# A change to a kernel

A Trainium2 kernel in Tile for eight cores. Each change is traced through the code before it is run; then its result is given, and at the end why.

## The inputs

From the reference program:

~~~python
kernel_name = 'mk_early_fusion_d1_tok_img512_r4_4e34ba'
~~~

The reference program's inputs, by name, type and shape, before any split over the cores:

~~~text
x: bfloat16 [8, 518, 518, 3]
txt: bfloat16 [8, 77, 128]
L0_tok_conv_w: bfloat16 [16, 16, 15, 128]
L0_tok_conv_b: bfloat16 [128]
L0_tok_gamma: bfloat16 [128]
L0_tok_beta: bfloat16 [128]
L0_tok_dense_w: bfloat16 [128, 128]
L0_tok_dense_b: bfloat16 [128]
L0_attn_W_in: bfloat16 [128, 1536]
L0_attn_b_in: bfloat16 [1536]
L0_attn_W_out: bfloat16 [512, 128]
L0_attn_b_out: bfloat16 [128]
L0_ffn_pos_w: bfloat16 [128, 1, 3]
L0_ffn_pos_b: bfloat16 [128]
L0_ffn_qkv_w: bfloat16 [384, 128]
L0_ffn_qkv_b: bfloat16 [384]
L0_ffn_wo_w: bfloat16 [128, 128]
L0_ffn_wo_b: bfloat16 [128]
~~~

## The kernel

This version passes the check below.

~~~python
import concourse.tile as tile
from concourse import mybir
F32 = mybir.dt.float32
BF = mybir.dt.bfloat16
Op = mybir.AluOpType
AF = mybir.ActivationFunctionType
T = 1101
NT = 9
G = 9
BIG = 64.0
def input_shard_spec():
    return {
        "x": (("core_a", "core_b", "hbm"), None, None, None),
        "txt": (("core_a", "core_b", "hbm"), None, None),
    }
def kernel(tc, ins, outs):
    nc = tc.nc
    V, S, P, TE = nc.vector, nc.scalar, nc.gpsimd, nc.tensor
    out = outs[0]
    def nt(i):
        return 128 if i < 8 else T - 1024
    with tc.sbuf_pool(name="const", bufs=1) as cp:
        ident = cp.tile([128, 128], BF, name="ident")
        V.memset(ident[:], 1.0)
        P.affine_select(out=ident[:], in_=ident[:], compare_op=Op.is_equal, fill=0.0, base=0, pattern=[[-1, 128]], channel_multiplier=1)
        identB = cp.tile([128, 128], BF, name="identB")
        V.tensor_scalar(out=identB[:], in0=ident[:], scalar1=BIG, scalar2=None, op0=Op.mult)
        identC = cp.tile([128, 128], BF, name="identC")
        V.tensor_scalar(out=identC[:], in0=ident[:], scalar1=2 * BIG, scalar2=None, op0=Op.mult)
        tri = cp.tile([128, 128], BF, name="tri")
        V.memset(tri[:], 0.0)
        P.affine_select(out=tri[:], in_=tri[:], compare_op=Op.is_ge, fill=-30000.0, base=0, pattern=[[1, 128]], channel_multiplier=-1)
        ones_r = cp.tile([1, 128], BF, name="ones_r")
        V.memset(ones_r[:], 1.0)
        onesd = cp.tile([128, 1], BF, name="onesd")
        V.memset(onesd[:], 1.0 / 128)
        cent = cp.tile([128, 128], BF, name="cent")
        V.tensor_scalar(out=cent[:], in0=ident[:], scalar1=-1.0 / 128, scalar2=None, op0=Op.add)
        neghalf = cp.tile([128, 16], F32, name="neghalf")
        V.memset(neghalf[:], -0.5)
        biasA = cp.tile([128, 1], F32, name="biasA")
        V.memset(biasA[:], -BIG)
        biasC = cp.tile([128, 1], F32, name="biasC")
        V.memset(biasC[:], -2 * BIG)
        h2c = cp.tile([128, NT, 128], F32, name="h2c")
        x2T = cp.tile([128, 1112], BF, name="x2T")
        V.memset(x2T[:], 0.0)
        mine = cp.tile([128, NT, 128], BF, name="mine")
        V.memset(mine[:, 8, :], 0.0)
        win = cp.tile([128, 3, 8, 64], BF, name="win")
        for s in range(3):
            nc.scalar.dma_start(out=win[:, s], in_=ins["L0_attn_W_in"][:, :].rearrange("p (a s c) -> p s a c", s=3, c=64)[:, s])
        wout = cp.tile([128, 4, 128], BF, name="wout")
        nc.scalar.dma_start(out=wout[:], in_=ins["L0_attn_W_out"][:, :].rearrange("(j p) c -> p j c", p=128))
        bin4 = cp.tile([4, 3, 2, 64], BF, name="bin4")
        for s in range(3):
            nc.scalar.dma_start(out=bin4[:, s], in_=ins["L0_attn_b_in"][:].rearrange("(p a s d) -> p s a d", p=4, a=2, s=3)[:, s])
        bout = cp.tile([1, 128], BF, name="bout")
        nc.scalar.dma_start(out=bout[:], in_=ins["L0_attn_b_out"][:].unsqueeze(0))
        wd = cp.tile([128, 128], BF, name="wd")
        nc.scalar.dma_start(out=wd[:], in_=ins["L0_tok_dense_w"][:, :])
        rows = cp.tile([8, 128], BF, name="rows")
        vecs = ["L0_tok_conv_b", "L0_tok_gamma", "L0_tok_beta", "L0_ffn_pos_b"]
        for k, nme in enumerate(vecs):
            nc.scalar.dma_start(out=rows[k : k + 1, :], in_=ins[nme][:].unsqueeze(0))
        bd = cp.tile([1, 128], BF, name="bd")
        nc.scalar.dma_start(out=bd[:], in_=ins["L0_tok_dense_b"][:].unsqueeze(0))
        fqkv = cp.tile([128, 3, 128], BF, name="fqkv")
        nc.scalar.dma_start(out=fqkv[:], in_=ins["L0_ffn_qkv_w"][:, :].rearrange("(s o) c -> o s c", s=3))
        fb = cp.tile([1, 3, 128], BF, name="fb")
        nc.scalar.dma_start(out=fb[:].rearrange("p a b -> p (a b)"), in_=ins["L0_ffn_qkv_b"][:].unsqueeze(0))
        wo = cp.tile([128, 128], BF, name="wo")
        nc.scalar.dma_start(out=wo[:], in_=ins["L0_ffn_wo_w"][:, :])
        wob = cp.tile([1, 128], BF, name="wob")
        nc.scalar.dma_start(out=wob[:], in_=ins["L0_ffn_wo_b"][:].unsqueeze(0))
        pw = cp.tile([128, 3], BF, name="pw")
        nc.scalar.dma_start(out=pw[:], in_=ins["L0_ffn_pos_w"][:, :, :].rearrange("c a k -> c (a k)"))
        txt = cp.tile([77, 128], BF, name="txt")
        nc.scalar.dma_start(out=txt[:], in_=ins["txt"][0, :, :])
        colv = cp.tile([128, 4], F32, name="colv")
        colb = cp.tile([128, 4], BF, name="colb")
        c0b = cp.tile([128, 128], F32, name="c0b")
        c1b = cp.tile([128, 128], F32, name="c1b")
        c2b = cp.tile([128, 128], F32, name="c2b")
        Ac = cp.tile([128, 128], BF, name="Ac")
        qb = cp.tile([128, 3, 4], F32, name="qb")
        qbv = cp.tile([128, 4], BF, name="qbv")
        wp = cp.tile([128, 3, 2, 2, 4, 32], BF, name="wp")
        V.memset(wp[:], 0.0)
        wv = cp.tile([128, 3, 128], BF, name="wv")
        wT = cp.tile([128, 3, 128], BF, name="wT")
        woT = cp.tile([128, 128], BF, name="woT")
        qkb = cp.tile([128, 2, 2], F32, name="qkb")
        bvo = cp.tile([128, 1], BF, name="bvo")
        pwf = cp.tile([128, 3], F32, name="pwf")
        pwq = cp.tile([128, 3], F32, name="pwq")
        fbp = cp.tile([1, 2, 2, 4, 32], BF, name="fbp")
        V.memset(fbp[:], 0.0)
        wpu = cp.tile([128, 2, 2, 4, 32], BF, name="wpu")
        V.memset(wpu[:], 0.0)
        with tc.psum_pool(name="psA", bufs=2) as pa:
            def small(shape, dt=F32):
                return pa.tile(shape, dt, name="s", tag="s")
            p_ = small([128, 8], BF)
            TE.transpose(p_[:, 0:4], rows[0:4, :], ident[0:4, 0:4])
            V.tensor_copy(out=colv[:], in_=p_[:, 0:4])
            V.tensor_copy(out=colb[:], in_=p_[:, 0:4])
            A_ = cp.tile([128, 128], BF, name="A_")
            V.tensor_scalar(out=A_[:], in0=wd[:], scalar1=colv[:, 1:2], scalar2=None, op0=Op.mult)
            p_ = small([128, 128])
            TE.matmul(p_[:], lhsT=cent[:], rhs=A_[:], start=True, stop=True)
            V.tensor_copy(out=Ac[:], in_=p_[:])
            p_ = small([128, 128])
            TE.matmul(p_[:], lhsT=colb[:, 2:3].to_broadcast([128, 128]), rhs=wd[:], start=True, stop=False)
            TE.matmul(p_[:], lhsT=ones_r[:], rhs=bd[:], start=False, stop=True)
            V.tensor_copy(out=c0b[:], in_=p_[:])
            p_ = small([128, 3, 4], BF)
            for s in range(3):
                TE.transpose(p_[:, s, :], bin4[:, s].rearrange('p a d -> p (a d)'), ident[0:4, 0:4])
            V.tensor_copy(out=qb[:], in_=p_[:])
            V.tensor_copy(out=qbv[:], in_=p_[:, 2, :])
            p_ = small([128, 128])
            for j in range(4):
                TE.matmul(p_[:], lhsT=qbv[:, j : j + 1].to_broadcast([128, 128]), rhs=wout[:, j, :], start=(j == 0), stop=False)
            TE.matmul(p_[:], lhsT=ones_r[:], rhs=bout[:], start=False, stop=True)
            V.tensor_copy(out=c1b[:], in_=p_[:])
            p_ = small([128, 4, 128], BF)
            for s in range(3):
                TE.transpose(p_[:, s, :], fqkv[:, s, :], ident[:])
            TE.transpose(p_[:, 3, :], wo[:], ident[:])
            V.tensor_copy(out=wT[:], in_=p_[:, 0:3, :])
            V.tensor_copy(out=woT[:], in_=p_[:, 3, :])
            V.tensor_copy(out=pwf[:], in_=pw[:])
            V.tensor_scalar(out=pwf[:, 1:2], in0=pwf[:, 1:2], scalar1=1.0, scalar2=None, op0=Op.add)
            sc = 128.0 ** -0.5
            V.tensor_scalar(out=pwq[:], in0=pwf[:], scalar1=sc, scalar2=None, op0=Op.mult)
            for k in range(3):
                V.tensor_scalar(out=wv[:, k, :], in0=wT[:, 2, :], scalar1=pwf[:, k : k + 1], scalar2=None, op0=Op.mult)
                for qk in range(2):
                    V.tensor_scalar(
                        out=wp[:, k, qk].rearrange("p g h s -> p (g h) s")[:, :, 0:16],
                        in0=wT[:, qk, :].rearrange("p (h d) -> p h d", d=16),
                        scalar1=(pwq if qk == 0 else pwf)[:, k : k + 1], scalar2=None, op0=Op.mult)
            for qk in range(2):
                V.tensor_copy(out=wpu[:, qk].rearrange("p g h s -> p (g h) s")[:, :, 0:16], in_=wT[:, qk, :].rearrange("p (h d) -> p h d", d=16))
                V.tensor_copy(out=fbp[:, qk].rearrange("p g h s -> p (g h) s")[:, :, 0:16], in_=fb[:, qk, :].rearrange("p (h d) -> p h d", d=16))
            p_ = small([128, 5])
            for qk in range(2):
                for g in range(2):
                    o = p_[:, qk * 2 + g : qk * 2 + g + 1]
                    TE.matmul(o, lhsT=wpu[:, qk, g].rearrange("p h s -> p (h s)"), rhs=colb[:, 3:4], start=True, stop=False)
                    TE.matmul(o, lhsT=fbp[:, qk, g].rearrange("p h s -> p (h s)"), rhs=ones_r[:, 0:1], start=False, stop=True)
            TE.matmul(p_[:, 4:5], lhsT=wT[:, 2, :], rhs=colb[:, 3:4], start=True, stop=False)
            TE.matmul(p_[:, 4:5], lhsT=fb[:, 2, :], rhs=ones_r[:, 0:1], start=False, stop=True)
            V.tensor_scalar(out=qkb[:, 0, :], in0=p_[:, 0:2], scalar1=sc, scalar2=None, op0=Op.mult)
            V.tensor_copy(out=qkb[:, 1, :], in_=p_[:, 2:4])
            V.tensor_copy(out=bvo[:], in_=p_[:, 4:5])
            p_ = small([128, 128])
            TE.matmul(p_[:], lhsT=bvo[:].to_broadcast([128, 128]), rhs=woT[:], start=True, stop=False)
            TE.matmul(p_[:], lhsT=ones_r[:], rhs=wob[:], start=False, stop=True)
            V.tensor_copy(out=c2b[:], in_=p_[:])
            with tc.sbuf_pool(name="act1", bufs=1) as ap, tc.sbuf_pool(name="wk1", bufs=3) as wk:
                h = ap.tile([128, NT, 128], F32, name="h")
                r1 = ap.tile([128, NT, 128], F32, name="r1")
                with tc.sbuf_pool(name="conv", bufs=1) as vp, tc.sbuf_pool(name="convx", bufs=2) as xp:
                    ws = []
                    cw = ins["L0_tok_conv_w"]
                    for s in range(5):
                        w_ = vp.tile([54, 18, 128], BF, name=f"ws{s}")
                        (P if s % 2 else V).memset(w_[:], 0.0)
                        off, u0 = ((1, 1), (0, 1), (2, 1), (1, 0), (1, 2))[s]
                        for c in range(3):
                            (nc.sync, nc.gpsimd)[c % 2].dma_start(
                                out=w_[off * 3 + c : off * 3 + c + 46 : 3, u0 : u0 + 16, :],
                                in_=cw[:, :, s * 3 + c, :].rearrange("u v d -> v u d"))
                        ws.append(w_)
                    weff = vp.tile([54, 18, 128], BF, name="weff")
                    for lo, n in ((0, 12), (12, 6)):
                        pb = pa.tile([128, 12, 128], F32, name="big", tag="big")
                        for u in range(0, n, 4):
                            m = min(4, n - u)
                            for s in range(5):
                                TE.matmul(pb[0:54, u : u + m, :], lhsT=ident[0:54, 0:54], rhs=ws[s][:, lo + u : lo + u + m, :], start=(s == 0), stop=(s == 4))
                        S.copy(out=weff[:, lo : lo + n, :], in_=pb[0:54, 0:n, :])
                    XT = vp.tile([54, 32, 514], BF, name="XT")
                    V.memset(XT[:, :, 0:1], 0.0)
                    x = ins["x"]
                    for r in range(4):
                        xt = xp.tile([128, 1544], BF, name="xt")
                        V.memset(xt[:, 0:4], 0.0)
                        nc.sync.dma_start(out=xt[:, 3:1542], in_=x[0, r * 128 : (r + 1) * 128, 0:513, :].rearrange("h w c -> h (w c)"))
                        for g in range(4):
                            pt = small([54, 8, 128], BF)
                            for k in range(8):
                                b = 48 * (g * 8 + k)
                                TE.transpose(pt[:, k, :], xt[:, b : b + 54], ident[:])
                            (V.tensor_copy if g % 2 else S.copy)(out=XT[:, g * 8 : g * 8 + 8, 1 + r * 128 : 129 + r * 128], in_=pt[:])
                    xr = vp.tile([1, 1544], BF, name="xr")
                    V.memset(xr[:, 0:4], 0.0)
                    nc.sync.dma_start(out=xr[:, 3:1542], in_=x[0, 512:513, 0:513, :].rearrange("h w c -> h (w c)"))
                    pt = small([54, 32])
                    for k in range(32):
                        TE.matmul(pt[:, k : k + 1], lhsT=xr[:, 48 * k : 48 * k + 54], rhs=ones_r[:, 0:1], start=True, stop=True)
                    V.tensor_copy(out=XT[:, :, 513:514], in_=pt[:].unsqueeze(2))
                    yT = vp.tile([128, 1024], BF, name="yT")
                    sq = vp.tile([128, 1024], BF, name="sq")
                    for hf in range(2):
                        py = small([128, 512])
                        for u in range(18):
                            r0 = hf * 256 + u
                            rhs = XT[:, :, r0 : r0 + 241 : 16].rearrange("p w r -> p r w")
                            TE.matmul(py[:], lhsT=weff[:, u, :], rhs=rhs, start=(u == 0), stop=(u == 17))
                        S.activation(out=yT[:, hf * 512 : hf * 512 + 512], in_=py[:], func=AF.Identity, bias=colv[:, 0:1])
                        pc = small([128, 512])
                        TE.matmul(pc[:], lhsT=cent[:], rhs=yT[:, hf * 512 : hf * 512 + 512], start=True, stop=True)
                        S.activation(out=sq[:, hf * 512 : hf * 512 + 512], in_=pc[:], func=AF.Square)
                    pv = small([128, 8])
                    for i in range(8):
                        TE.matmul(pv[:, i : i + 1], lhsT=sq[:, i * 128 : i * 128 + 128], rhs=onesd[:], start=True, stop=True)
                    rs = vp.tile([128, 8], F32, name="rs")
                    V.tensor_scalar(out=rs[:], in0=pv[:], scalar1=1e-3, scalar2=None, op0=Op.add)
                    P.tensor_tensor(out=rs[:], in0=rs[:], in1=neghalf[:, 0:8], op=Op.pow)
                    for i in range(8):
                        ph = small([128, 128])
                        TE.matmul(ph[:], lhsT=yT[:, i * 128 : i * 128 + 128], rhs=Ac[:], start=True, stop=True)
                        V.scalar_tensor_tensor(out=h[:, i, :], in0=ph[:], scalar=rs[:, i : i + 1], in1=c0b[:], op0=Op.mult, op1=Op.add)
                    V.tensor_copy(out=h[0:77, 8, :], in_=txt[:])
                x1T = ap.tile([128, NT * 128], BF, name="x1T")
                V.memset(x1T[:, T:], 0.0)
                QT = ap.tile([128, 4, NT * 128], BF, name="QT")
                KT = ap.tile([128, 4, NT * 128], BF, name="KT")
                V1 = ap.tile([128, NT, 8, 65], BF, name="V1")
                V.memset(V1[:, :, :, 64:65], 1.0)
                def ln(src, n, dst):
                    st = wk.tile([128, 6], F32, name="st")
                    mv = wk.tile([128, 2], F32, name="mv")
                    rr = wk.tile([128, 1], F32, name="rr")
                    V.bn_stats(st[:n], src)
                    V.bn_aggr(mv[:n], st[:n])
                    V.tensor_scalar(out=rr[:n], in0=mv[:n, 1:2], scalar1=1e-5, scalar2=None, op0=Op.add)
                    P.tensor_tensor(out=rr[:n], in0=rr[:n], in1=neghalf[:n, 0:1], op=Op.pow)
                    V.tensor_scalar(out=dst, in0=src, scalar1=mv[:n, 0:1], scalar2=rr[:n, 0:1], op0=Op.subtract, op1=Op.mult)
                for i in range(NT):
                    n = nt(i)
                    x1 = wk.tile([128, 128], BF, name="x1")
                    ln(h[:n, i, :], n, x1[:n])
                    pt = small([128, 128], BF)
                    TE.transpose(pt[:, :n], x1[:n, :], ident[:n, :n])
                    V.tensor_copy(out=x1T[:, i * 128 : i * 128 + n], in_=pt[:, :n])
                    P.tensor_tensor(out=r1[:n, i, :], in0=h[:n, i, :], in1=x1[:n], op=Op.add)
                    P.tensor_tensor(out=r1[:n, i, :], in0=r1[:n, i, :], in1=c1b[:n], op=Op.add)
                for j in range(4):
                    for s, dst in ((0, QT), (1, KT)):
                        pb = pa.tile([128, 1536], F32, name="big", tag="big")
                        for c, n in ((0, 512), (512, 512), (1024, 128)):
                            TE.matmul(pb[:, c : c + n], lhsT=win[:, s, 2 * j : 2 * j + 2, :].rearrange('p a d -> p (a d)'), rhs=x1T[:, c : c + n], start=True, stop=True)
                        if s == 0:
                            S.activation(out=dst[:, j, :], in_=pb[:, 0:1152], func=AF.Identity, bias=qb[:, s, j : j + 1])
                        else:
                            V.tensor_scalar(out=dst[:, j, :], in0=pb[:, 0:1152], scalar1=qb[:, s, j : j + 1], scalar2=None, op0=Op.add)
                for i in range(NT):
                    n = nt(i)
                    pv = small([128, 8, 64])
                    TE.matmul(pv[:n], lhsT=x1T[:, i * 128 : i * 128 + n], rhs=win[:, 2], start=True, stop=True)
                    (V.tensor_copy if i % 2 else S.copy)(out=V1[:n, i, :, 0:64], in_=pv[:n])
                for i in range(NT):
                    n = nt(i)
                    hp = (8, 4, 4, 2, 2, 2, 1, 1, 1)[i]
                    on = wk.tile([128, 8, 64], BF, name="on")
                    for hg in range(2):
                        po = small([128, 4, 65])
                        m = min(hp, 4)
                        for h0 in range(0, 4, m):
                            pb = pa.tile([128, 12, 128], F32, name="big", tag="big")
                            for hh in range(m):
                                j, a = h0 + hh, hg
                                for kt in range(i + 1):
                                    o = pb[:, hh * (i + 1) + kt, 0:n]
                                    TE.matmul(o, lhsT=KT[64 * a : 64 * a + 64, j, kt * 128 : kt * 128 + 128], rhs=QT[64 * a : 64 * a + 64, j, i * 128 : i * 128 + n], start=True, stop=(kt < i))
                                    if kt == i:
                                        TE.matmul(o, lhsT=ident[:], rhs=tri[:, 0:n], start=False, stop=True)
                            nb = m * (i + 1)
                            pe = wk.tile([128, 12, 128], BF, name="pe")
                            S.activation(out=pe[:, 0:nb, 0:n], in_=pb[:, 0:nb, 0:n], func=AF.Exp, scale=0.125)
                            for hh in range(m):
                                hd = 2 * (h0 + hh) + hg
                                for kt in range(i + 1):
                                    kn = nt(kt)
                                    TE.matmul(po[:n, h0 + hh, :], lhsT=pe[:kn, hh * (i + 1) + kt, 0:n], rhs=V1[:kn, kt, hd, :], start=(kt == 0), stop=(kt == i))
                        rc = wk.tile([128, 4, 1], F32, name="rc")
                        V.reciprocal(out=rc[:n], in_=po[:n, :, 64:65])
                        V.tensor_tensor(out=on[:n].rearrange('p (j a) d -> p a j d', a=2)[:, hg], in0=po[:n, :, 0:64], in1=rc[:n].to_broadcast([n, 4, 64]), op=Op.mult)
                    pt = small([128, 4, 128], BF)
                    for j in range(4):
                        TE.transpose(pt[:, j, :n], on[:n, 2 * j : 2 * j + 2, :].rearrange('p a d -> p (a d)'), ident[:n, :n])
                    oT = wk.tile([128, 4, 128], BF, name="oT")
                    V.tensor_copy(out=oT[:, :, :n], in_=pt[:, :, :n])
                    pw_ = small([128, 128])
                    for j in range(4):
                        TE.matmul(pw_[:n], lhsT=oT[:, j, :n], rhs=wout[:, j, :], start=(j == 0), stop=(j == 3))
                    h2 = wk.tile([128, 128], F32, name="h2")
                    V.tensor_tensor(out=h2[:n], in0=pw_[:n], in1=r1[:n, i, :], op=Op.add)
                    P.tensor_tensor(out=h2c[:n, i, :], in0=h2[:n], in1=c2b[:n], op=Op.add)
                    x2 = wk.tile([128, 128], BF, name="x2")
                    ln(h2[:n], n, x2[:n])
                    pt = small([128, 128], BF)
                    TE.transpose(pt[:, :n], x2[:n, :], ident[:n, :n])
                    V.tensor_copy(out=x2T[:, 1 + i * 128 : 1 + i * 128 + n], in_=pt[:, :n])
            QT2 = cp.tile([128, 8, 1104], BF, name="QT2")
            P.memset(QT2[:], 0.0)
            KT2 = cp.tile([128, 2, G, 123], BF, name="KT2")
            V2 = cp.tile([128, G, 8, 17], BF, name="V2")
            V.memset(V2[:, :, :, 16:17], 1.0)
            for g in range(2):
                pb = pa.tile([128, 1536], F32, name="big", tag="big")
                for c, n in ((0, 512), (512, 512), (1024, 77)):
                    for k in range(3):
                        TE.matmul(pb[:, c : c + n], lhsT=wp[:, k, 0, g].rearrange("p h s -> p (h s)"), rhs=x2T[:, c + k : c + k + n], start=(k == 0), stop=(k == 2))
                for hh in range(4):
                    sl = slice(32 * hh, 32 * hh + 16)
                    if hh % 2:
                        S.activation(out=QT2[sl, g * 4 + hh, 0:T], in_=pb[sl, 0:T], func=AF.Identity, bias=qkb[sl, 0, g : g + 1])
                    else:
                        V.tensor_scalar(out=QT2[sl, g * 4 + hh, 0:T], in0=pb[sl, 0:T], scalar1=qkb[sl, 0, g : g + 1], scalar2=None, op0=Op.add)
                pb = pa.tile([128, 3, 512], F32, name="big", tag="big")
                for c in range(G):
                    for k in range(3):
                        TE.matmul(pb[:, c // 3, (c % 3) * 123 : (c % 3) * 123 + 123], lhsT=wp[:, k, 1, g].rearrange("p h s -> p (h s)"),
                                  rhs=x2T[:, c + k : c + k + 9 * 122 + 1 : 9], start=(k == 0), stop=(k == 2))
                V.tensor_scalar(out=KT2[:, g].rearrange("p (a b) e -> p a (b e)", a=3), in0=pb[:, :, 0:369], scalar1=qkb[:, 1, g : g + 1], scalar2=None, op0=Op.add)
            for c in range(G):
                pv = small([128, 8, 16])
                for k in range(3):
                    TE.matmul(pv[:123], lhsT=x2T[:, c + k : c + k + 9 * 122 + 1 : 9], rhs=wv[:, k, :], start=(k == 0), stop=(k == 2))
                (V.tensor_copy if c % 2 else S.copy)(out=V2[:123, c, :, 0:16], in_=pv[:123])
        with tc.psum_pool(name="psB", bufs=1) as pbp, tc.sbuf_pool(name="wk2", bufs=3) as wk:
            nk = [123 if c < 3 else 122 for c in range(G)]
            units = [(i, hd) for i in range(NT) for hd in range(8)]
            U = len(units)
            Ls, l9s, cds, tbs, nbs, Ms, tps, PTs, paccs, vas, tp9s, PT9s = ({} for _ in range(12))
            def qs_(u):
                i, hd = units[u]
                return QT2[:, hd, i * 128 : i * 128 + nt(i)]
            def fill(u, b):
                L = Ls[u, b] = pbp.tile([128, 492], F32, name=f"L{b}", tag=f"L{b}", bufs=2)
                i, hd = units[u]
                TE.matmul(L[: nt(i), :], lhsT=qs_(u), rhs=KT2[:, hd // 4, 4 * b : 4 * b + 4, :], start=True, stop=True)
            def fill9(u):
                i, hd = units[u]
                l9 = l9s[u // 4] = pbp.tile([128, 4, 128], F32, name="l9", tag="l9", bufs=1)
                for k in range(4):
                    TE.matmul(l9[: nt(i), k, 0:123], lhsT=qs_(u + k), rhs=KT2[:, hd // 4, 8, :], start=True, stop=True)
            def cmax(u, c):
                i, hd = units[u]
                n = nt(i)
                if u not in cds:
                    cds[u] = wk.tile([128, G, 8], F32, name="cd")
                if c < 8:
                    V.max(cds[u][:n, c, :], Ls[u, c // 4][:n, (c % 4) * 123 : (c % 4) * 123 + nk[c]])
                else:
                    V.max(cds[u][:n, 8, :], l9s[u // 4][:n, hd % 4, 0 : nk[8]])
            def merge(u, step):
                i, hd = units[u]
                n = nt(i)
                cf = cds[u][:n].rearrange("p a b -> p (a b)")
                if step == 0:
                    if hd == 0:
                        tbs[i] = wk.tile([128, 8, 8], F32, name="tb")
                        vas[i] = wk.tile([128, 8, 8], F32, name="va")
                    V.max(vas[i][:n, hd], cf)
                elif step == 1:
                    V.match_replace(cf, vas[i][:n, hd], cf, -3.0e38)
                elif step == 2:
                    V.max(tbs[i][:n, hd, :], cf)
                else:
                    nb = nbs[u] = wk.tile([128, 1], F32, name="nb")
                    V.scalar_tensor_tensor(out=nb[:n], in0=vas[i][:n, hd, 0:1], scalar=2.0 ** -20, in1=tbs[i][:n, hd, 7:8], op0=Op.mult, op1=Op.subtract)
            def mask9(u):
                i, hd = units[u]
                n = nt(i)
                M9 = Ms[u, 9] = wk.tile([128, 4, 123], BF, name="M9")
                V.tensor_tensor(out=M9[:n], in0=l9s[u // 4][:n, :, 0:123], in1=tbs[i][:n, hd - 3 : hd + 1, 7:8].to_broadcast([n, 4, 123]), op=Op.is_ge)
            def sign(u, b):
                n = nt(units[u][0])
                M = Ms[u, b] = wk.tile([128, 492], BF, name="M", bufs=6)
                S.activation(out=M[:n], in_=Ls[u, b][:n, :], func=AF.Sign, bias=nbs[u][:n, 0:1])
            def tfill(u, b):
                i, hd = units[u]
                n = nt(i)
                tp = tps[u, b] = pbp.tile([128, 4, 128], F32, name="tp", tag="tp", bufs=2)
                for cc in range(4):
                    if b < 2:
                        c = 4 * b + cc
                        TE.matmul(tp[:123, cc, 0:n], lhsT=Ms[u, b][:n, cc * 123 : cc * 123 + 123], rhs=identB[:n, :n], start=True, stop=False)
                        TE.matmul(tp[:123, cc, 0:n], lhsT=KT2[:, hd // 4, c, :], rhs=qs_(u), start=False, stop=True)
                    else:
                        TE.matmul(tp[:123, cc, 0:n], lhsT=Ms[u, 9][:n, cc, :], rhs=identC[:n, :n], start=True, stop=False)
                        TE.matmul(tp[:123, cc, 0:n], lhsT=KT2[:, hd // 4, 8, :], rhs=qs_(u - 3 + cc), start=False, stop=True)
            def texp(u, b):
                n = nt(units[u][0])
                PT = PTs[u, b] = wk.tile([128, 4, 128], BF, name="PT")
                S.activation(out=PT[:123, :, 0:n], in_=tps[u, b][:123, :, 0:n], func=AF.Exp, bias=(biasA if b < 2 else biasC)[:123])
            def pv_(u, b):
                i, hd = units[u]
                n = nt(i)
                if hd == 0 and b == 0:
                    paccs[i] = pbp.tile([128, 8, 17], F32, name="pacc", tag="pacc", bufs=1)
                for cc in range(4):
                    c = 4 * b + cc if b < 2 else 8
                    h_ = hd if b < 2 else hd - 3 + cc
                    TE.matmul(paccs[i][:n, h_, :], lhsT=PTs[u, b][: nk[c], cc, 0:n], rhs=V2[: nk[c], c, h_, :],
                              start=(hd == 0 and c == 0), stop=(hd == 7 and b == 2 and cc == 3))
            ons, pfs = {}, {}
            def finish_(i, step):
                n = nt(i)
                if step == 0:
                    pacc = paccs[i]
                    rc = wk.tile([128, 8, 1], F32, name="rc")
                    V.reciprocal(out=rc[:n], in_=pacc[:n, :, 16:17])
                    on = ons[i] = wk.tile([128, 8, 16], BF, name="on")
                    V.tensor_tensor(out=on[:n], in0=pacc[:n, :, 0:16], in1=rc[:n].to_broadcast([n, 8, 16]), op=Op.mult)
                elif step == 1:
                    pt = pbp.tile([128, 128], BF, name="pt", tag="tp", bufs=2)
                    TE.transpose(pt[:, :n], ons[i][:n].rearrange("p a b -> p (a b)"), ident[:n, :n])
                    oT = ons[i] = wk.tile([128, 128], BF, name="oT")
                    S.copy(out=oT[:, :n], in_=pt[:, :n])
                elif step == 2:
                    pf = pbp.tile([128, 128], F32, name="pf", tag="pacc", bufs=1)
                    TE.matmul(pf[:n], lhsT=ons[i][:, :n], rhs=woT[:], start=True, stop=True)
                    V.tensor_tensor(out=mine[:n, i, :], in0=pf[:n], in1=h2c[:n, i, :], op=Op.add)
            jobs = []
            for u in range(U):
                jobs += [(u, 0), (u, 1)]
                if u % 4 == 3:
                    jobs.append((u, 2))
            for b in range(2):
                fill(0, b)
            fill9(0)
            for b in range(2):
                fill(1, b)
            for c in range(9):
                cmax(0, c)
            pend = []
            done_tile, fin = None, []
            def advance():
                j = pend.pop(0)
                pv_(*j)
                i, hd = units[j[0]]
                if j[1] == 2 and hd == 7:
                    fin.append([i, 0])
            for u in range(U):
                nx = u + 1 < U
                last = u % 4 == 3
                merge(u, 0)
                if nx:
                    cmax(u + 1, 0 if last else 8)
                merge(u, 1)
                if nx:
                    cmax(u + 1, 1 if last else 0)
                merge(u, 2)
                if nx:
                    cmax(u + 1, 2 if last else 1)
                merge(u, 3)
                for b in range(2):
                    sign(u, b)
                    if u + 2 < U:
                        fill(u + 2, b)
                if nx:
                    for c in range(3 if last else 2, 8):
                        cmax(u + 1, c)
                if fin:
                    finish_(*fin[0])
                    fin[0][1] += 1
                    if fin[0][1] == 3:
                        fin.pop(0)
                if last:
                    mask9(u)
                    if nx:
                        fill9(u + 1)
                        cmax(u + 1, 8)
                for b in (0, 1, 2) if last else (0, 1):
                    if len(pend) == 2:
                        texp(*pend[0])
                        tfill(u, b)
                        advance()
                    else:
                        tfill(u, b)
                    pend.append((u, b))
            while pend:
                texp(*pend[0])
                advance()
            for st in range(3):
                finish_(NT - 1, st)
        every = cp.tile([128, 8, NT * 128], BF, name="every")
        with tc.collective(replica_groups=[list(range(8))], shared_outs=[every[:]], sems=1) as cc:
            (recv,) = cc.sems
            cc.remote_dma_broadcast_einops(every[:], mine[:].rearrange("p a b -> p (a b)"), remote_sem=recv, repeat="R p f -> S p R f")
            cc.wait_inc(recv, 16, acquire=[every[:]])
        ev = every[:].rearrange("p b (t c) -> p b t c", c=128)
        for b in range(8):
            eng = (nc.sync, nc.scalar)[b % 2]
            eng.dma_start(out=out[b, 0:1024, :].rearrange("(t p) c -> p t c", p=128), in_=ev[:, b, 0:8, :])
            eng.dma_start(out=out[b, 1024:T, :], in_=ev[0:77, b, 8, :])
~~~

## The check

Each version is built for the chip and then run in the instruction-level simulator with its race detector on. The run must end, and the outputs must be finite and agree with the reference within bounds. A version can fail by a data race, a semaphore race, a deadlock, NaN or inf, wrong values, a read of memory that it has not written, or a refusal by the build. The simulator fills memory that was never written with NaN and refuses most reads of bytes that still belong to an earlier tile. Tile gives a tile its slot at its first write; tiles of one tag take their slots in the order in which the code first writes them, while other ready work may be reordered; a deadlock over slots is found when the kernel is built. The race detector takes semaphore waits and drains, with what follows from them, as order. Queue order serves between TensorE's matmuls and transposes, except in the row-tile case below; on another engine it does not order a compute instruction's write after an earlier compute instruction's read, whatever the distance. It also counts as data races, when nothing orders them, two engines on one PSUM bank and 32-partition quadrant, reads included; two matmuls from different row tiles of one tiling mode into one bank and quadrant; and two Pool instructions in which different Q7 cores both read or both write the same 16 partitions, the cores being counted from each operand's start partition. A wait on an engine's compute instruction covers its earlier compute instructions. Most reads of SBUF or PSUM bytes last written under another tensor's name are refused, padding included.

## Change 1, to the kernel above

~~~diff
--- before.py
+++ after.py
@@ -333,7 +333,7 @@
                 for k in range(3):
                     TE.matmul(pv[:123], lhsT=x2T[:, c + k : c + k + 9 * 122 + 1 : 9], rhs=wv[:, k, :], start=(k == 0), stop=(k == 2))
                 (V.tensor_copy if c % 2 else S.copy)(out=V2[:123, c, :, 0:16], in_=pv[:123])
-        with tc.psum_pool(name="psB", bufs=1) as pbp, tc.sbuf_pool(name="wk2", bufs=3) as wk:
+        with tc.psum_pool(name="psB", bufs=1) as pbp, tc.sbuf_pool(name="wk2", bufs=3) as wk, tc.manual_schedule(engines={mybir.EngineType.PE, mybir.EngineType.Activation, mybir.EngineType.DVE}):
             nk = [123 if c < 3 else 122 for c in range(G)]
             units = [(i, hd) for i in range(NT) for hd in range(8)]
             U = len(units)
@@ -410,7 +410,12 @@
                     h_ = hd if b < 2 else hd - 3 + cc
                     TE.matmul(paccs[i][:n, h_, :], lhsT=PTs[u, b][: nk[c], cc, 0:n], rhs=V2[: nk[c], c, h_, :],
                               start=(hd == 0 and c == 0), stop=(hd == 7 and b == 2 and cc == 3))
-            ons, pfs = {}, {}
+            ons = {}
+            zer = wk.tile([128, 136], BF, name='zer', bufs=1)
+            V.memset(zer[:], 0.0)
+            def keep(i):
+                n = nt(i)
+                TE.matmul(paccs[i][:n].rearrange("p a b -> p (a b)"), lhsT=ident[:, :n], rhs=zer[:], start=False, stop=False)
             def finish_(i, step):
                 n = nt(i)
                 if step == 0:
@@ -461,6 +466,10 @@
                 if nx:
                     cmax(u + 1, 2 if last else 1)
                 merge(u, 3)
+                if last:
+                    mask9(u)
+                    if nx:
+                        fill9(u + 1)
                 for b in range(2):
                     sign(u, b)
                     if u + 2 < U:
@@ -473,11 +482,8 @@
                     fin[0][1] += 1
                     if fin[0][1] == 3:
                         fin.pop(0)
-                if last:
-                    mask9(u)
-                    if nx:
-                        fill9(u + 1)
-                        cmax(u + 1, 8)
+                if last and nx:
+                    cmax(u + 1, 8)
                 for b in (0, 1, 2) if last else (0, 1):
                     if len(pend) == 2:
                         texp(*pend[0])
@@ -486,6 +492,9 @@
                     else:
                         tfill(u, b)
                     pend.append((u, b))
+                if u > 1 and (u % 8) not in (0, 1, 2):
+                    for _ in range(0):
+                        keep(units[u - 1][0])
             while pend:
                 texp(*pend[0])
                 advance()
~~~

### Trace

1. Hunks in order.
 - Hunk 1: the `psB`/`wk2` block gains `tc.manual_schedule(engines={PE, Activation, DVE})`. It touches the issue order of the three engines and every slot wait inside the block.
 - Hunk 2: `pfs` is dropped. `zer` [128,136] BF (`bufs=1`, 272 bytes per partition) and its DVE memset are added, and `keep(i)` is defined as a matmul onto `paccs[i]`.
 - Hunk 3: `mask9(u)` and `fill9(u + 1)` move up, ahead of the `sign`/`fill` loop. They touch `l9` (one slot), `M9`, and `tbs`.
 - Hunk 4: the old place keeps only `cmax(u + 1, 8)`, under `last and nx`.
 - Hunk 5: `keep` sits inside `for _ in range(0)`.

2. Hunk 5 and the `keep` part of hunk 2. `range(0)` has no trips, so no `keep` matmul is ever traced. The question of a `start=False` matmul onto an unwritten `pacc` does not arise. `zer` is written by `V.memset(zer[:], 0.0)` and read by nobody. `pfs` appears in no other printed line; `finish_` uses a local `pf`. These parts are inert, at 288 bytes of growth per partition (272 padded to a multiple of 32).

3. Hunks 3 and 4: does the moved `mask9` read anything not yet written? At u=3 it reads `l9s[0]`, all four k, written by `fill9(0)`. It also reads `tbs[0][:, 0:4, 7:8]`, whose rows 0..3 were written by `merge(0..3, 2)`. `merge(3, 2)` stands two calls above it. The order holds.

 Does `fill9(4)` overwrite `l9` before its last reader? The readers of group 0 are `cmax(0..3, 8)` and `mask9(3)`. `cmax(1, 8)`, `cmax(2, 8)` and `cmax(3, 8)` are traced at u=0, 1, 2 by `cmax(u + 1, 0 if last else 8)`, and `mask9(3)` comes just before `fill9(4)`. The slot is free once DVE reaches the end of `mask9`, and nothing DVE does before that waits for `fill9(4)`. `cmax(4, 8)` follows and precedes `merge(4, 0)`. At u=71, `nx` is false and both are skipped. This move closes.

4. Hunk 1: what does order in the code now mean? The three engines named in `manual_schedule` are taken out of the scheduler's free ordering, so each issues in the order in which the code writes its instructions. The body of `manual_schedule` is not printed; its name and engine set carry that meaning. The Trainium skill's PSUM page says that the ScalarE and VectorE queues are strict FIFO and that TensorE matmuls start and complete in program order. An instruction blocked on a slot therefore blocks everything behind it on its engine. Each tag must be checked for a first write whose slot is released only by something later on the same queue.

5. Tags `L0`/`L1`, two slots each. Units 0 and 1 are filled before the loop. `fill(2, b)` at u=0 needs the slot of `Ls[0, b]`, whose readers are `cmax(0, c)` and `sign(0, b)`, all traced earlier. `sign(0, b)` on ACT needs `nbs[0]` from DVE's `merge(0, 3)`, also earlier. The same holds at u=35 and at u=69 (`fill(71, b)`). No cycle here.

6. Tag `tp`, two slots, in the plain path. u=0 has `pend` empty, so `tfill(0,0)` and `tfill(0,1)` take both slots with no `texp`, and `pend` is [(0,0),(0,1)]. At u=1, b=0: `texp(0,0)`, then `tfill(1,0)`, then `pv_(0,0)`. The slot is freed by an ACT instruction already traced. From here every iteration ends with `len(pend) == 2`: two `tp` tiles are filled and their exps are not yet traced. The plain path closes.

7. Tag `tp` is also taken by `finish_` step 1: `pt = pbp.tile([128, 128], BF, name="pt", tag="tp", bufs=2)`. When does that run? At the end of u=7 (jobs b=0,1,2) `pend` is [(7,1),(7,2)]. At u=8 the first trip pops (7,1) and the second pops (7,2), so `fin` becomes [[0, 0]] and `pend` is [(8,0),(8,1)]. At u=9, `finish_(0, 0)` runs; then `texp(8,0)`, `tfill(9,0)`, `texp(8,1)`, `tfill(9,1)`, leaving `pend` as [(9,0),(9,1)].

 At u=10, `finish_(0, 1)` runs before the job loop. Both `tp` slots belong to `tps[9,0]` and `tps[9,1]`. The only readers that release them are `texp(9,0)` and `texp(9,1)`, and the first of these is traced in the job loop of u=10, after `finish_`.

8. Could ACT still run `texp(9,0)` first? In code order ACT has `sign(10,0)`, `sign(10,1)`, then `S.copy(out=oT[:, :n], in_=pt[:, :n])`, then `texp(9,0)`. The copy reads `pt`, so it waits for `TE.transpose(pt[:, :n], ...)`. The transpose waits for a `tp` slot, hence for `texp(9,0)`, which stands behind the copy on ACT. That is a closed circle: transpose → `texp(9,0)` → `S.copy` → transpose. Before the change, the scheduler was free to put the ready `texp(9,0)` ahead of the copy; with ACT pinned it is not.

9. Tag `pacc`, one slot, shows the same kind of circle independently. `paccs[1]` is first written by `pv_(8, 0)`, in the job loop of u=9, after `finish_(0, 0)` has read `paccs[0]`; that handover is in order. `finish_(0, 2)` at u=11 writes `pf` under `tag="pacc", bufs=1`. The one slot is held by `paccs[1]`, whose last reader is `finish_(1, 0)` at u=17, and whose accumulation still needs `pv_` for units up to 15. On PE those matmuls come after the `pf` matmul in the code. With PE in code order, `pf` waits for `paccs[1]`'s release and the release waits for PE to pass `pf`. Free ordering let `pf` be delayed until then; pinned order does not.

10. Remaining places. The `M` tag (six slots) and `PT` (three) are taken after earlier readers in code order: `sign(u)` needs the slots of `sign(u-3)`, read by `tfill(u-3)`. `M9` is written once per four units with three slots. `nb`, `cd`, `tb` and `va` have three slots each and old readers are traced well before reuse. The operands of the moved instructions are unchanged, and no GpSimd instruction occurs in the block.

11. Weighing. The moved `mask9`/`fill9` and the dead `keep` are harmless. The pinned order makes two slot cycles, independent of timing: `tp` at u=10 is met first, `pacc` at u=11 would follow. Slots are assigned when the kernel is built, so the expectation is that the build reports a deadlock before any value is computed. The remaining doubt is whether `manual_schedule` really pins code order, since its body is not printed.

Verdict before the run: it deadlocks (chance of passing: 5 in 100).

### Result

The version deadlocked.

~~~text
concourse.bass_interp.DeadlockException: Deadlock detected!
Tile pt_2825 (needed by I-2826, InstMatmult from kernel.py::429) is waiting for a slot of tag 'tp' of pool 'psB' (bufs=2); all of that tag's slots are held by tp_2773, tp_2789.
If the tiles on a line above must be live at the same time, raise bufs= for their tag or give some of them another tag.
Core 0, ins I-2828, InstTensorCopy from kernel.py::431 deadlocked waiting for instruction I-2826, InstMatmult from kernel.py::429 to complete in instruction I-2828
Core 0, ins I-2830, InstActivation from kernel.py::402 deadlocked waiting for instruction I-2828, InstTensorCopy from kernel.py::431 to start in instruction I-2830
Core 0, ins I-2832, InstMatmult from kernel.py::394 deadlocked waiting for instruction I-2826, InstMatmult from kernel.py::429 to start in instruction I-2832
Core 0, ins I-2833, InstMatmult from kernel.py::395 deadlocked waiting for instruction I-2832, InstMatmult from kernel.py::394 to start in instruction I-2833
Core 0, ins I-2833, InstMatmult from kernel.py::395 deadlocked waiting for instruction I-2826, InstMatmult from kernel.py::429 to start in instruction I-2833
Core 0, ins I-2834, InstMatmult from kernel.py::394 deadlocked waiting for instruction I-2833, InstMatmult from kernel.py::395 to start in instruction I-2834
Core 0, ins I-2834, InstMatmult from kernel.py::394 deadlocked waiting for instruction I-2826, InstMatmult from kernel.py::429 to start in instruction I-2834
Core 0, ins I-2835, InstMatmult from kernel.py::395 deadlocked waiting for instruction I-2834, InstMatmult from kernel.py::394 to start in instruction I-2835
Core 0, ins I-2835, InstMatmult from kernel.py::395 deadlocked waiting for instruction I-2833, InstMatmult from kernel.py::395 to start in instruction I-2835
Core 0, ins I-2835, InstMatmult from kernel.py::395 deadlocked waiting for instruction I-2826, InstMatmult from /opt
~~~

## Trying a fix

Steps 7 and 8 found this: the message's pt_2825 is the transpose of `finish_(0, 1)`, tp_2773 and tp_2789 are the tiles of unit 9, I-2828 is `S.copy`, and I-2830 is the `texp` queued behind it. Step 9's `pf` circle on `pacc` is mended too.

~~~diff
--- before.py
+++ after.py
@@ -431,5 +431,5 @@
                     S.copy(out=oT[:, :n], in_=pt[:, :n])
                 elif step == 2:
-                    pf = pbp.tile([128, 128], F32, name="pf", tag="pacc", bufs=1)
+                    pf = pbp.tile([128, 128], F32, name="pf", tag="tp", bufs=2)
                     TE.matmul(pf[:n], lhsT=ons[i][:, :n], rhs=woT[:], start=True, stop=True)
                     V.tensor_tensor(out=mine[:n, i, :], in0=pf[:n], in1=h2c[:n, i, :], op=Op.add)
@@ -478,9 +478,4 @@
                     for c in range(3 if last else 2, 8):
                         cmax(u + 1, c)
-                if fin:
-                    finish_(*fin[0])
-                    fin[0][1] += 1
-                    if fin[0][1] == 3:
-                        fin.pop(0)
                 if last and nx:
                     cmax(u + 1, 8)
@@ -488,4 +483,9 @@
                     if len(pend) == 2:
                         texp(*pend[0])
+                        if fin and b == 0:
+                            finish_(*fin[0])
+                            fin[0][1] += 1
+                            if fin[0][1] == 3:
+                                fin.pop(0)
                         tfill(u, b)
                         advance()
~~~

After `texp(*pend[0])` one `tp` slot is free; `pt` or `pf` takes it, and its copy or add frees it before `tfill`. At u=9, `finish_(0, 0)` still precedes `pv_(8, 0)`, the next `pacc` write. `pf` needs 512 of the slot's 2048 bytes, so the eight banks stay eight. Every other slot wait looks backwards in the code. What remains is a hidden race or a scheduling rule of `manual_schedule` that the unfinished build never reached. Chance of passing: 88 in 100.

The patched version passed the check.

The run confirms that both mended waits close together: the build ends and the outputs agree, though the patched version was not run on a chip. The move of `finish_` and the new tag of `pf` were not run apart, so the need for the `pf` hunk rests on step 9. The patch cures the fault and keeps every line of the change.

## Why change 1 failed

The deciding rule comes from the code and the message: the named engines issue in written order, so the first write of a tile must not wait for a slot whose release is written behind it on the same queue, or on another queue behind an instruction that needs that write.

The same `pt` line stands in the passing kernel. There the scheduler could put the ready `texp` first, and that freedom was all that protected it.

The build stops with no program.

The trace in hindsight. The forecast was right, for the right cause. Steps 7 and 8 decided it, and the message shows their circle.

Step 3 has a small miscount: in the changed code `merge(3, 2)` stands three calls above `mask9(3)`, with `cmax(4, 2)` and `merge(3, 3)` between them, not two. The order it argues for still holds.

Step 4 rested on a guess about `manual_schedule`, whose body is not printed. The message has the `texp` wait for the copy ahead of it to start, which supports the guess and settles the doubt in step 11 for ACT.

Step 9's second circle, `pf` behind `paccs[1]` at u=11, follows from the code but no run showed it. The patched version does not have it, because `pf` now takes a `tp` slot that `texp` has just freed.

To carry over. When engines are pinned to written order, check at each first write of a shared tag whether all its slots are held by tiles whose releasing reader comes later on the same queue, or behind an instruction that waits for that write.
